# A change to a kernel

A Trainium2 kernel in raw Bass. Each change is traced through the code before it is run; then its result is given, and at the end why.

## The inputs

From the reference program:

~~~python
kernel_name = 'mk_adaln_attn_ffn_d1_seqx_r4_ed4c62'
~~~

The reference program's inputs, by name, type and shape:

~~~text
x: float32 [128, 64, 1024]
itok_B_0_15: int32 [128]
L0_cond_weights: float32 [16, 64, 64]
L0_attn_Wqkv: float32 [1024, 768]
L0_attn_bqkv: float32 [768]
L0_attn_Wo: float32 [256, 1024]
L0_attn_bo: float32 [1024]
L0_cond2_weight: float32 [16, 1024, 1024]
L0_ffn_W: float32 [1024, 1024]
L0_ffn_b: float32 [1024]
L0_ffn_A: float32 [64, 1024]
L0_ffn_B: float32 [1024, 64]
L0_ffn_gate_w: float32 [4, 1024]
L0_ffn_gate_b: float32 [4]
~~~

## The kernel

This version passes the check below. Parts that the changes do not touch are left out, as marked.

~~~python
from contextlib import ExitStack
import concourse.bass as bass
from concourse import mybir
F32, F16, I32 = mybir.dt.float32, mybir.dt.float16, mybir.dt.int32
ALU = mybir.AluOpType
ACT = mybir.ActivationFunctionType
AX = mybir.AxisListType
P = 128
S = 64
T = 1024
K = T // P
DH = 256
NC = 16
R = 64
RANKS = (8, 16, 32, 64)
G4 = len(RANKS)
RG = R + G4
BT = K * S
PT2 = 2 * BT
GR = 2 * PT2
RING = 4
PART = 2
STAGE = 2
UNIT = PART * T
TS = 4
PIECES = ((0, T), (T, T + T // 2), (T + T // 2, 2 * T))
NPC = len(PIECES)
SX = 16.0
SZ = 4.0
SC = 16.0
SW = 256.0
SP = 256.0
SU = 32.0
SO = SZ * SU
SQ = SZ * SC
EXP_SCALE = 1.0 / (SQ * SQ * DH ** 0.5)
MASKED = -1.0e30
B_QK, B_V, B_O, B_F, NBIAS = 0, 4, 6, 14, 22
def wait(eng, sem, i, a, b):
    if isinstance(i, int):
        if a * i + b > 0:
            eng.wait_ge(sem, a * i + b)
    else:
        assert a + b > 0, "the first looped step would wait for nothing: peel it"
        eng.wait_ge(sem, a * i + b)
def build(nc, NB, x_in, ids_in, wc_in, wqkv_in, wo_in, w2_in, w_in, ag_in, bl_in, bias_in, gb_in, out, x1, ws):
    NP = NB // 2
    GA = NP // 2
    IA = GA // 2
    NSL, GB, IB = NP, GA, IA
    assert GA % RING == 0 and NB <= P
    HALF, NLOAD = NB // 2, NC + 1
    UNITS_A, UNITS = NC * TS, NC * TS + K // PART
    assert UNITS_A == NP
    FA = 8 * GA
    ctx = ExitStack()
    with ctx:
        def sb(name, shape, dt):
            return ctx.enter_context(nc.sbuf_tensor(name, shape, dt))
        def sem(name):
            return ctx.enter_context(nc.semaphore(name))
        xr = sb("xr", [P, RING * GR], F32)
        stage = sb("stage", [P, STAGE, PART * T], F32)
        w2 = sb("w2", [P, 2, 2 * K * T], F16)
# ... lines 65 to 70 left out
        NQ = 3 * DH
# ... lines 72 to 81 left out
        zh_flat = sb("zh", [P, 2 * NQ], F16)
        zl_flat = sb("zl", [P, 2 * NQ], F16)
        zh = zh_flat[:, :].rearrange("p (r n) -> p r n", r=2)
        zl = zl_flat[:, :].rearrange("p (r n) -> p r n", r=2)
        qkh = sb("qkh", [P, 4, P], F16)
        qkl = sb("qkl", [P, 4, P], F16)
        wcf = sb("wcf", [P, 4, 2 * P], F32)
        wch = sb("wch", [P, 2, 2 * P], F16)
        wcl = sb("wcl", [P, 2, 2 * P], F16)
# ... lines 91 to 122 left out
        bias = sb("bias", [P, NBIAS], F32)
        biasq = sb("biasq", [P, 6], F32)
# ... lines 125 to 129 left out
        def carve(rows_, n):
            taken[0] += n
            assert taken[0] <= 2 * K * P
            return scratch[0:rows_, taken[0] - n:taken[0]]
        idc_i = sb("idc_i", [P, 1], I32)
        idr_i = sb("idr_i", [P, NB], I32)
# ... lines 136 to 150 left out
        iota_e = sb("iota_e", [P, NC], F32)
        place = sb("place", [P, 1], F32)
        per_c = sb("per_c", [NC, 14], F32)
        E_, CNT, ONE, UPTO, USED = (per_c[:, n:n + 1] for n in range(5))
        START = [per_c[:, 5 + n:6 + n] for n in range(2)]
        VALID = [per_c[:, 7 + n:8 + n] for n in range(2)]
        KEY = [per_c[:, 9 + n:10 + n] for n in range(2)]
        AT = [per_c[:, 11 + n:12 + n] for n in range(2)]
        late = sb("late", [1, 2], F32)
        order = sb("order", [1, NB + NSL + 3 * NLOAD + 2], I32)
        SRC, NEED, COND, STREAM, AFTER = 0, NB, NB + NSL, NB + NSL + NLOAD, NB + NSL + 2 * NLOAD
        BEGIN = AFTER + NLOAD
        S_OWN, S_SLOT, S_COUNT, S_UPTO, S_KEYS, S_ROWKEYS, S_SEGMENTS = 3, 10, 11, 12, 23, 24, 40
        bank = [ctx.enter_context(nc.psum_tensor(f"bank{n}", [P, 512], F32)) for n in range(8)]
        zps = [[bank[0], bank[1]], [bank[2], bank[3]]]
        qkps, chps, wops = bank[4], bank[5], [bank[6], bank[7]]
        c2ps, fps, gps, trps = bank[0:4], [bank[4], bank[5]], bank[6], bank[7]
        mtps = trps[:, 0:P].bitcast(F16)
        s_ids, s_bias, s_gb = sem("ids_loaded"), sem("biases_loaded"), sem("gate_bias_loaded")
        s_x_first = sem("x_of_pair_0_loaded")
        s_unit = [sem(f"weight_unit_{n}_loaded") for n in ("even", "odd")]
        s_wuh, s_wul = sem("unit_piece_hi"), sem("unit_piece_lo")
        s_us = [sem(f"weight_unit_{n}_stored") for n in ("even", "odd")]
        s_pt = [sem(f"condition_part{t}_loaded") for t in range(TS)]
        s_wh, s_wl = sem("weight_hi_made"), sem("weight_lo_made")
        s_cst, s_pm0, s_zero = sem("constants_made"), sem("pool_memsets"), sem("zeros_made")
        s_bq = sem("scaled_biases")
        s_sort, s_sp = sem("sort_step"), sem("sort_products")
        s_order = sem("order_ready")
        s_x, s_slots = [sem("x_even_loaded"), sem("x_odd_loaded")], sem("first_slots_loaded")
        s_st = [sem("x1_even_stored"), sem("x1_odd_stored")]
        s_last = sem("x1_last_stored")
        s_out = [sem("out_even_stored"), sem("out_odd_stored")]
        s_wc = [sem(f"mix{n}_loaded") for n in range(4)]
        s_xh, s_xl = sem("x_hi"), sem("x_lo")
        s_z, s_zh, s_zl = sem("z_done"), sem("z_hi"), sem("z_lo")
        s_wch, s_wcl = sem("mix_hi"), sem("mix_lo")
        s_qk, s_qkh, s_qkl = sem("qk_done"), sem("qk_hi"), sem("qk_lo")
        s_s, s_sm, s_e = sem("scores_done"), sem("scores_masked"), sem("exp_done")
        s_r, s_p = sem("sum_inverted"), sem("probs_ready")
# ... lines 191 to 193 left out
        s_fs = sem("ffn_cross_added")
        s_f, s_ft, s_res = sem("out_chunk_done"), sem("residual_biased"), sem("out_chunk_residual")
        s_turn_sp, s_turn_dve, s_turn_pool = sem("sp_turns"), sem("dve_turns"), sem("pool_turns")
        s_c2, s_tt, s_yf = sem("y_set_done"), sem("y_hilo_copied"), sem("y_summed")
# ... lines 198 to 201 left out
        early = w2[:, 0, :].bitcast(F32)
        chunks = []
        for k in range(K):
            chunks.append((wqkv_in[:, k * NQ:(k + 1) * NQ], early[:, k * NQ:(k + 1) * NQ], wq_h[:, k, :], wq_l[:, k, :]))
        for k in range(2):
            for n in range(0, T, T // 2):
                c = slice(n, n + T // 2)
                at = k * T + n
                chunks.append((wo_in[:, at:at + T // 2], early[:, K * NQ + at:K * NQ + at + T // 2],
                               wo_h[:, k, c], wo_l[:, k, c]))
        chunks.append((ag_in.rearrange("p (k n) -> p k n", k=K), late_f[:, 0:K * RG].rearrange("p (k n) -> p k n", k=K),
                       ag[:, :, 0:RG], ag[:, :, RG:2 * RG]))
        chunks.append((bl_in, late_f[:, T:2 * T], bl_h[:, :], bl_l[:, :]))
        NCH = len(chunks)
        s_chunk = [sem(f"chunk{n}_loaded") for n in range(NCH)]
        def unit_halves(q, final):
            if final is not None:
                return [wf[:, h * K * T + final * UNIT:h * K * T + (final + 1) * UNIT] for h in range(2)]
            return [split_w[:, q % 2, h, :] for h in range(2)]
        def group_cols(g, lo=0, n=GR):
            return xr[:, bass.ds((g % RING) * GR + lo, n)]
        def batch_view(i, q, b):
            v = group_cols(2 * i + q // 2, (q % 2) * PT2 + b * BT, BT)
            return v.rearrange("p (k s) -> p k s", k=K)
        def split_view(q, b, half):
            return xs[:, q % 2, :, half * P + b * S:half * P + (b + 1) * S]
        def chunk_view(g, m):
            return group_cols(g).rearrange("p (b k s) -> p b k s", b=4, k=K)[:, :, m, :]
        def group_before(i, u):
            if u == 1:
                return i, 0
            return None if isinstance(i, int) and i == 0 else (i - 1, 1)
        def out_share(q, n, last):
            if last and q >= 2:
                return [] if q == 2 else [2 * n, 2 * n + 1]
            return [4 * (q % 2) + n]
        def x_ready(eng, i, q, phase_b):
            u = (q // 2) % 2
            n = q // 4
            if phase_b and isinstance(i, int) and i == 0 and q < 2:
                eng.wait_ge(s_slots, 64)
            elif phase_b:
                wait(eng, s_x[u], i, 64, 16 * IA + 64 * (n + u))
            elif isinstance(i, int) and i == 0 and q == 0:
                eng.wait_ge(s_x_first, 16)
            else:
                wait(eng, s_x[u], i, 16, 16 * (n + 1))
        block = ctx.enter_context(nc.Block())
        @block.sync
        def _(sp):
            def load_x(i, u):
                sp.dma_start(group_cols(2 * i + u), x_in[bass.ds(2 * i + u, 1), :, :].rearrange("a p n -> (a p) n")
                             ).then_inc(s_x[u], 16)
            def load_mix(i, q):
                n = q % 4
                wait(sp, s_wcl, i, 4, q - 3)
                sp.sem_inc(s_turn_sp, 1)
                for b in range(2):
                    e = sp.value_load(idr_i[0:1, bass.ds(8 * i + 2 * q + b, 1)], min_val=0, max_val=NC - 1)
                    dst = wcf[b * S:(b + 1) * S, n, :].rearrange("p (t d) -> p t d", t=2)[:, :, b * S:(b + 1) * S]
                    src = wc_in[bass.ds(e, 1), :, :, :].rearrange("a c t d -> (a c) t d")
                    sp.dma_start(dst, src).then_inc(s_wc[n], 16)
            def load_chunk(n):
                src, dst, _, _ = chunks[n]
                sp.dma_start(dst, src).then_inc(s_chunk[n], 16)
            def store_x1(i, u):
                wait(sp, s_res, i, 16, 8 * (u + 1))
                sp.sem_inc(s_turn_sp, 1)
                sp.dma_start(x1[bass.ds(4 * (2 * i + u), 4), :, :].rearrange("b p n -> p b n"),
                             group_cols(2 * i + u).rearrange("p (b n) -> p b n", b=4)).then_inc(s_st[u], 16)
            def load_unit(i, q):
                if isinstance(i, int) and 4 * i + q >= UNITS_A:
                    n = 4 * i + q - UNITS_A
                    src = w_in[:, n * UNIT:(n + 1) * UNIT]
                else:
                    src = w2_in[bass.ds(i, 1), :, q * UNIT:(q + 1) * UNIT].rearrange("a p n -> (a p) n")
                sp.dma_start(stage[:, q % 2, :], src).then_inc(s_unit[q % 2], 16)
            def store_unit(i, q):
                dst = ws[bass.ds(i, 1), :, q, :, :].rearrange("a p h n -> (a p) h n")
                sp.dma_start(dst, split_w[:, q % 2, :, :]).then_inc(s_us[q % 2], 16)
            def unit_turn(i, q, load=True):
                wait(sp, s_wul, i, 4 * NPC, NPC * (q - 1))
                sp.sem_inc(s_turn_sp, 1)
                if q < 2:
                    store_unit(i - 1, q + 2)
                else:
                    store_unit(i, q - 2)
                if load:
                    load_unit(i, q)
            def batches(i, u):
                return [sp.value_load(order[0:1, bass.ds(SRC + 4 * (2 * i + u) + b, 1)], min_val=0, max_val=NB - 1)
                        for b in range(4)]
            sp.dma_start(idr_i[:, :], ids_in.to_broadcast([P, NB])).then_inc(s_ids, 16)
            sp.dma_start(idc_i[0:NB, :], ids_in.rearrange("a b -> b a")).then_inc(s_ids, 16)
            sp.dma_start(group_cols(0, 0, PT2), x_in[0, :, 0:PT2]).then_inc(s_x_first, 16)
            for n in range(2):
                load_chunk(n)
            sp.dma_start(bias[:, :], bias_in).then_inc(s_bias, 16)
            for n in range(2, 5):
                load_chunk(n)
            sp.dma_start(group_cols(0, PT2, PT2), x_in[0, :, PT2:GR]).then_inc(s_x[0], 16)
            sp.wait_ge(s_ids, 32)
            sp.wait_ge(s_zero, 1)
            load_chunk(5)
            load_mix(0, 0)
            for n in range(6, K):
                load_chunk(n)
            load_mix(0, 1)
            for n in range(2):
                sp.sem_inc(s_us[n], 16)
            load_unit(0, 0)
            load_x(0, 1)
            load_unit(0, 1)
            for n in range(K, NCH):
                load_chunk(n)
            for h in range(2):
                sp.dma_start(gb[:, h, :], gb_in.to_broadcast([P, G4])).then_inc(s_gb, 16)
            def body(i, first=False, last=False):
                for u in range(2):
                    if not last:
                        wait(sp, s_st[u], i, 16, 0)
                        sp.sem_inc(s_turn_sp, 1)
                        wait(sp, s_x[u], i, 16, 16)
                        sp.sem_inc(s_turn_sp, 1)
                        load_x(i + 1, u)
# ... lines 327 to 344 left out
            sp.wait_ge(s_order, 1)
            seconds = batches(0, 1)
            sp.wait_ge(s_st[0], 16 * (IA - 1))
            body(IA - 1, last=True)
            last_g = group_cols(GA - 1).rearrange("p (b n) -> p b n", b=4)
            for h in range(2):
                sp.wait_ge(s_res, FA - 4 + 4 * h)
                n = slice(h * BT // 2, (h + 1) * BT // 2)
                sp.dma_start(x1[NB - 4:NB, :, n].rearrange("b p n -> p b n"), last_g[:, :, n]).then_inc(s_last, 16)
            def load_slots(i, u, rs):
                for b, r in enumerate(rs):
                    sp.dma_start(group_cols(2 * i + u, b * BT, BT),
                                 x1[bass.ds(r, 1), :, :].rearrange("a p n -> (a p) n")).then_inc(s_x[u], 16)
            def store_out(i, u):
                rs = batches(i, u)
                wait(sp, s_res, i, 16, FA + 8 * (u + 1))
                sp.sem_inc(s_turn_sp, 1)
                for b, r in enumerate(rs):
                    sp.dma_start(out[bass.ds(r, 1), :, :].rearrange("a p n -> (a p) n"),
                                 group_cols(2 * i + u, b * BT, BT)).then_inc(s_out[u], 16)
            sp.wait_ge(s_st[1], 16 * (IA - 1))
            sp.wait_ge(s_st[0], 16 * IA)
# ... lines 367 to 371 left out
            def body_b(i, first=False, last=False):
                for u in range(2):
                    if not last:
                        rs = batches(i + 1, u)
                        wait(sp, s_out[u], i, 64, 0)
                        sp.sem_inc(s_turn_sp, 1)
                        wait(sp, s_x[u], i, 64, 16 * IA + 64 * u)
                        sp.sem_inc(s_turn_sp, 1)
                        load_slots(i + 1, u, rs)
                    if u == 1:
                        store_out(i, 0)
                    elif not first:
                        store_out(i - 1, 1)
            body_b(0, first=True)
            with sp.Fori(1, IB - 1) as i:
                body_b(i)
            body_b(IB - 1, last=True)
            store_out(IB - 1, 1)
            for u in range(2):
                sp.wait_ge(s_out[u], 64 * IB)
        @block.gpsimd
        def _(pool):
            pool.memset(ident[:, :], 0.0).then_inc(s_pm0, 1)
            pool.memset(ones[:, :], 1.0).then_inc(s_pm0, 1)
            pool.memset(ONE, 1.0).then_inc(s_pm0, 1)
            pool.iota(cols[:, 0:1], pattern=[[0, 1]], base=0, channel_multiplier=1,
                      allow_small_or_imprecise_dtypes=True).then_inc(s_cst, 1)
            pool.iota(iota_e[:, :], pattern=[[1, NC]], base=0, channel_multiplier=0,
                      allow_small_or_imprecise_dtypes=True).then_inc(s_cst, 1)
            pool.iota(iota_s[:, :], pattern=[[1, NB]], base=0, channel_multiplier=0,
                      allow_small_or_imprecise_dtypes=True).then_inc(s_cst, 1)
            pool.iota(E_, pattern=[[0, 1]], base=0, channel_multiplier=1,
                      allow_small_or_imprecise_dtypes=True).then_inc(s_cst, 1)
            pool.wait_ge(s_pm0, 3)
            pool.affine_select(out=lower[:, :], in_=ones[:, 0:NB], compare_op=ALU.is_gt, fill=0.0, base=0,
# ... lines 407 to 419 left out
            def link(ins):
                done[0] += 1
                ins.then_inc(s_sort, 1)
                pool.wait_ge(s_sort, done[0])
            def find_segments():
                pool.wait_ge(s_sort, S_UPTO)
                link(pool.tensor_tensor(START[0], UPTO, CNT, ALU.subtract))
                link(pool.tensor_scalar(USED, CNT, 1.0, None, ALU.min))
# ... lines 428 to 436 left out
            def order_segments():
                pool.wait_ge(s_sort, S_ROWKEYS)
                done[0] = S_ROWKEYS
                for u in range(2):
# ... lines 441 to 449 left out
            def write_order():
                pool.wait_ge(s_sort, S_SEGMENTS + 1)
                done[0] = S_SEGMENTS + 1
                n = NB + 4 * NLOAD
# ... lines 454 to 472 left out
            PACE = 8
# ... lines 474 to 490 left out
            def first_slots():
                rs = [pool.value_load(order[0:1, SRC + b:SRC + b + 1], min_val=0, max_val=NB - 1) for b in range(4)]
                begin_even, begin_last = [pool.value_load(order[0:1, BEGIN + n:BEGIN + n + 1], min_val=1,
                                                          max_val=16 * IA + 33) for n in range(2)]
# ... lines 495 to 500 left out
                pool.sem_inc(s_turn_pool, 1)
                for b, r in enumerate(rs):
                    pool.dma_start(group_cols(0, b * BT, BT),
                                   x1[bass.ds(r, 1), :, :].rearrange("a p n -> (a p) n")).then_inc(s_slots, 16)
            pool.wait_ge(s_wl, K + 4)
            pool.wait_ge(s_order, 1)
            load_condition(0)
# ... lines 508 to 513 left out
        def _(act):
            Copy, Iden = ACT.Copy, ACT.Identity
            def x_hi(i, q, phase_b=False):
                x_ready(act, i, q, phase_b)
                for b in range(2):
                    last = nc.scalar.activation(split_view(q, b, 0), batch_view(i, q, b), Copy, scale=SX)
                last.then_inc(s_xh, 1)
            def mix_hi(i, q):
                wait(act, s_wc[q % 4], i, 32, 32 * (q // 4 + 1))
                wait(act, s_u, i, 4, q - 1)
                nc.scalar.activation(wch[:, q % 2, :], wcf[:, q % 4, :], Copy, scale=SC).then_inc(s_wch, 1)
            def chunk_hi(n):
                _, src, hi, _ = chunks[n]
                act.wait_ge(s_chunk[n], 16)
                nc.scalar.activation(hi, src, Copy, scale=SW).then_inc(s_wh, 1)
            x_hi(0, 0)
            for n in range(K):
                chunk_hi(n)
                if n == 5:
                    mix_hi(0, 0)
                if n == 6:
                    x_hi(0, 1)
            def unit_hi(i, q, pieces, final=None):
                for c in pieces:
                    if c == 0:
                        wait(act, s_unit[q % 2], i, 32, 16 * (q // 2) + 16)
                        if final is None:
                            wait(act, s_us[q % 2], i, 32, 16 * (q // 2))
                    lo, hi = PIECES[c]
                    nc.scalar.activation(unit_halves(q, final)[0][:, lo:hi], stage[:, q % 2, lo:hi], Copy,
                                         scale=SW).then_inc(s_wuh, 1)
            def out_chunks(i, u, ms, phase_b=False):
                n0 = FA if phase_b else 0
                b0 = B_F if phase_b else B_O
                for m in ms:
                    x_ready(act, i, 2 * u + 1, phase_b)
                    split = (NP if phase_b else 0) + 2 * u + 2
                    wait(act, s_xl, i, 4, split)
                    ring = chunk_view(2 * i + u, m)
                    nc.scalar.activation(ring, ring, Iden, bias=bias[:, b0 + m:b0 + m + 1]).then_inc(s_ft, 1)
            def z_hi(i, q):
                wait(act, s_z, i, 4, q + 1)
                for h in range(2):
                    e = nc.scalar.activation(zh[:, q % 2, h * 384:(h + 1) * 384], zps[q % 2][h][:, 0:384], Copy,
                                             scale=SZ / (SX * SW))
                e.then_inc(s_zh, 1)
            def a_step(i, q, last=False):
                u, j = q // 2, q % 2
                before = group_before(i, u)
                def oo(n):
                    if before:
                        out_chunks(*before, out_share(q, n, last))
                    elif n % 2 == 1:
                        chunk_hi(K + 2 * q + n // 2)
                end = last and q == 3
                if end:
                    oo(0)
                else:
                    unit_hi(i, q, (0, 1))
                wait(act, s_qk, i, 4, q + 1)
                for c in range(4):
                    e = nc.scalar.activation(qkh[:, c, :], qkps[:, c * P:(c + 1) * P], Iden, bias=biasq[:, c:c + 1])
                e.then_inc(s_qkh, 1)
                if not end:
                    mix_hi(i, q + 1)
                unit_hi(i, q, (0,) if end else (2,))
                oo(1 if end else 0)
                wait(act, s_sm, i, 4, q + 1)
                nc.scalar.activation(ex[:, :], sm[:, :], ACT.Exp, bias=soft[:, 0:1], scale=-1.0,
                                     accum_out=soft[:, 1:2]).then_inc(s_e, 1)
                if not (last and q >= 2):
                    x_hi(i, q + 2)
                oo(2 if end else 1)
                wait(act, s_t, i, 4, q + 1)
                nc.scalar.copy(pth[:, :], chps[:, 0:P]).then_inc(s_pth, 1)
                if end:
                    unit_hi(i, q, (1,))
                oo(3 if end else 2)
                wait(act, s_u, i, 4, q + 1)
                nc.scalar.activation(uh[:, :], chps[:, 0:P], Copy, scale=SU / (SC * SP)).then_inc(s_uh, 1)
                if end:
                    unit_hi(i, q, (2,))
                else:
                    z_hi(i, q + 1)
                    oo(3)
                wait(act, s_o, i, 4, q + 1)
                for c in range(2):
                    e = nc.scalar.activation(oh[:, u, c, j * P:(j + 1) * P], chps[:, c * P:(c + 1) * P], Iden,
                                             bias=biasq[:, 4 + c:5 + c])
                e.then_inc(s_oh, 1)
            def a_body(i, last=False):
                for q in range(4):
                    a_step(i, q, last)
            act.sem_inc(s_last, 1)
            act.wait_ge(s_bias, 16)
            nc.scalar.activation(biasq[:, 0:4], bias[:, B_QK:B_QK + 4], Copy, scale=SQ).then_inc(s_bq, 1)
            nc.scalar.activation(biasq[:, 4:6], bias[:, B_V:B_V + 2], Copy, scale=SO).then_inc(s_bq, 1)
            act.wait_ge(s_bq, 2)
            z_hi(0, 0)
# ... lines 613 to 617 left out
            def y_set(i, q, t):
                wait(act, s_c2, i, 16, 4 * q + t + 1 + TS)
                wait(act, s_yf, i, 16, 4 * q + t - 1)
                src = c2ps[t][:, :].rearrange("p (m h n) -> p m h n", m=2, h=2)
                nc.scalar.activation(tt[:, t % 2, :, :], src[:, :, 1, :], Copy, scale=1.0 / SW).then_inc(s_tt, 1)
                wait(act, s_yf, i, 16, 4 * q + t + 1)
                nc.scalar.copy(yh[:, q // 2, 2 * t:2 * t + 2, (q % 2) * P:(q % 2 + 1) * P], yf[:, t % 2, :, :]
                               ).then_inc(s_yh, 1)
            def gate_copy(i, q):
                wait(act, s_g, i, 4, q + 1)
                wait(act, s_gs, i, 4, q)
                nc.scalar.copy(gt[:, :], gps[:, RG:2 * RG]).then_inc(s_gt, 1)
            def gate_exp(i, u):
                wait(act, s_dd, i, 2, u + 1)
                nc.scalar.activation(ee[:, :, :], dd[:, :, :], ACT.Exp).then_inc(s_ee, 1)
            def middle_copy(i, u):
                wait(act, s_mt, i, 2, u + 1)
                nc.scalar.copy(mT[:, :], mtps).then_inc(s_mT, 1)
# ... lines 636 to 664 left out
            def b_body(i, first=False, last=False):
                for q in range(4):
                    b_step(i, q, first, last)
# ... lines 668 to 677 left out
        def _(dve):
# ... lines 679 to 684 left out
            def link(ins):
                done[0] += 1
                ins.then_inc(s_sort, 1)
                dve.wait_ge(s_sort, done[0])
            def dve_copy(n, dst, src):
                dve.wait_ge(s_sp, n)
                return v.tensor_copy(dst, src)
# ... lines 692 to 707 left out
            def unit_lo(i, q, pieces, final=None):
                for c in pieces:
                    wait(dve, s_wuh, i, 4 * NPC, NPC * q + c + 1)
                    lo, hi = PIECES[c]
                    high, low = unit_halves(q, final)
                    v.scalar_tensor_tensor(out=low[:, lo:hi], in0=stage[:, q % 2, lo:hi], scalar=SW,
                                           in1=high[:, lo:hi], op0=ALU.mult, op1=ALU.subtract).then_inc(s_wul, 1)
            def x_lo(i, q, b, phase_b=False):
                x_ready(dve, i, q, phase_b)
                wait(dve, s_xh, i, 4, (NP if phase_b else 0) + q + 1)
                e = v.scalar_tensor_tensor(out=split_view(q, b, 1), in0=batch_view(i, q, b), scalar=SX,
                                           in1=split_view(q, b, 0), op0=ALU.mult, op1=ALU.subtract)
                if b == 1:
                    e.then_inc(s_xl, 1)
            def mix_lo(i, q):
                wait(dve, s_wch, i, 4, q + 1)
                v.scalar_tensor_tensor(out=wcl[:, q % 2, :], in0=wcf[:, q % 4, :], scalar=SC, in1=wch[:, q % 2, :],
                                       op0=ALU.mult, op1=ALU.subtract).then_inc(s_wcl, 1)
            def chunk_lo(n):
                _, src, hi, lo = chunks[n]
                dve.wait_ge(s_wh, n + 1)
                v.scalar_tensor_tensor(out=lo, in0=src, scalar=SW, in1=hi, op0=ALU.mult,
                                       op1=ALU.subtract).then_inc(s_wl, 1)
            link(dve_copy(1, CNT, trps[0:NC, 0:1]))
            for b in range(2):
                x_lo(0, 0, b)
            for n in range(K):
                chunk_lo(n)
                if n == 0:
                    link(dve_copy(2, UPTO, trps[0:NC, 0:1]))
                if n == 5:
                    mix_lo(0, 0)
                if n == 6:
                    for b in range(2):
                        x_lo(0, 1, b)
            def residual(i, u, ms, phase_b=False):
                n0 = FA if phase_b else 0
                for m in ms:
                    wait(dve, s_ft, i, 16, n0 + 8 * u + m + 1)
                    wait(dve, s_f, i, 16, n0 + 8 * u + m + 1)
                    ring = chunk_view(2 * i + u, m)
                    if phase_b:
                        cross = fps[m % 2][:, 2 * P:4 * P].rearrange("p (b s) -> p b s", b=4)
                        v.scalar_tensor_tensor(out=ring, in0=cross, scalar=1.0 / (SX * SW), in1=ring,
                                               op0=ALU.mult, op1=ALU.add).then_inc(s_fs, 1)
                        wait(dve, s_fs, i, 16, 8 * u + m + 1)
                    src, scale = (fps, 1.0 / (SX * SW)) if phase_b else (wops, 1.0 / (SO * SW))
                    v.scalar_tensor_tensor(out=ring, in0=src[m % 2][:, 0:2 * P].rearrange("p (b s) -> p b s", b=4),
                                           scalar=scale, in1=ring, op0=ALU.mult, op1=ALU.add).then_inc(s_res, 1)
            def z_lo(i, q):
                wait(dve, s_zh, i, 4, q + 1)
                for h in range(2):
                    c = slice(h * 384, (h + 1) * 384)
                    e = v.scalar_tensor_tensor(out=zl[:, q % 2, c], in0=zps[q % 2][h][:, 0:384],
                                               scalar=SZ / (SX * SW), in1=zh[:, q % 2, c], op0=ALU.mult,
                                               op1=ALU.subtract)
                e.then_inc(s_zl, 1)
            def a_step(i, q, last=False):
                u, j = q // 2, q % 2
                before = group_before(i, u)
                def oo(n):
                    if before:
                        residual(*before, out_share(q, n, last))
                    elif n % 2 == 1:
                        chunk_lo(K + 2 * q + n // 2)
                end = last and q == 3
                if end:
                    oo(0)
                else:
                    unit_lo(i, q, (0, 1))
                wait(dve, s_qkh, i, 4, q + 1)
                for c in range(4):
                    e = v.scalar_tensor_tensor(out=qkl[:, c, :], in0=qkps[:, c * P:(c + 1) * P],
                                               scalar=biasq[:, c:c + 1], in1=qkh[:, c, :], op0=ALU.add,
                                               op1=ALU.subtract)
                e.then_inc(s_qkl, 1)
                if end:
                    unit_lo(i, q, (0,))
                else:
                    mix_lo(i, q + 1)
                oo(1 if end else 0)
                wait(dve, s_s, i, 4, q + 1)
                dve.sem_inc(s_turn_dve, 1)
                v.tensor_tensor_reduce(out=sm[:, :], in0=chps[:, 0:P], in1=mask[:, :], scale=-EXP_SCALE,
                                       scalar=3.0e38, op0=ALU.add, op1=ALU.min,
                                       accum_out=soft[:, 0:1]).then_inc(s_sm, 1)
                wait(dve, s_e, i, 4, q + 1)
                v.reciprocal(soft[:, 2:3], soft[:, 1:2]).then_inc(s_r, 1)
                wait(dve, s_r, i, 4, q + 1)
                v.tensor_scalar(pn[:, :], ex[:, :], soft[:, 2:3], SP, ALU.mult, ALU.mult).then_inc(s_p, 1)
                if not end:
                    unit_lo(i, q, (2,))
                if not (last and q >= 2):
                    x_lo(i, q + 2, 0)
                oo(2 if end else 1)
                wait(dve, s_pth, i, 4, q + 1)
                v.tensor_tensor(ptl[:, :], chps[:, 0:P], pth[:, :], ALU.subtract).then_inc(s_ptl, 1)
                if not (last and q >= 2):
                    x_lo(i, q + 2, 1)
                if end:
                    unit_lo(i, q, (1,))
                oo(3 if end else 2)
                wait(dve, s_uh, i, 4, q + 1)
                v.scalar_tensor_tensor(out=ul[:, :], in0=chps[:, 0:P], scalar=SU / (SC * SP), in1=uh[:, :],
                                       op0=ALU.mult, op1=ALU.subtract).then_inc(s_ul, 1)
                if end:
                    unit_lo(i, q, (2,))
                else:
                    z_lo(i, q + 1)
                    oo(3)
                wait(dve, s_oh, i, 4, q + 1)
                for c in range(2):
                    e = v.scalar_tensor_tensor(out=ol[:, u, c, j * P:(j + 1) * P], in0=chps[:, c * P:(c + 1) * P],
                                               scalar=biasq[:, 4 + c:5 + c], in1=oh[:, u, c, j * P:(j + 1) * P],
                                               op0=ALU.add, op1=ALU.subtract)
                e.then_inc(s_ol, 1)
            def a_body(i, last=False):
                for q in range(4):
                    a_step(i, q, last)
            z_lo(0, 0)
            dve_copy(3, row_keys[:, :], trps[0:NC, 0:2 * NC]).then_inc(s_sort, 1)
            a_step(0, 0)
            dve_copy(4, rows[:, :], trps[0:1, 0:NB + 4 * NLOAD + NSL]).then_inc(s_sort, 1)
            for q in range(1, 4):
                a_step(0, q)
# ... lines 833 to 837 left out
            def y_set(i, q, t):
                wait(dve, s_yl, i, 16, 4 * q + t - 1)
                wait(dve, s_tt, i, 16, 4 * q + t + 1)
                src = c2ps[t][:, :].rearrange("p (m h n) -> p m h n", m=2, h=2)
                v.scalar_tensor_tensor(out=yf[:, t % 2, :, :], in0=src[:, :, 0, :], scalar=1.0 / SW, in1=tt[:, t % 2, :, :],
                                       op0=ALU.mult, op1=ALU.add).then_inc(s_yf, 1)
                wait(dve, s_yh, i, 16, 4 * q + t + 1)
                c = slice((q % 2) * P, (q % 2 + 1) * P)
                v.tensor_tensor(yl[:, q // 2, 2 * t:2 * t + 2, c], yf[:, t % 2, :, :], yh[:, q // 2, 2 * t:2 * t + 2, c],
                                ALU.subtract).then_inc(s_yl, 1)
            def gate_sum(i, q):
                wait(dve, s_gt, i, 4, q + 1)
                v.tensor_tensor(gs[:, q % 2, :], gps[:, 0:RG], gt[:, :], ALU.add).then_inc(s_gs, 1)
            STEPS = 12
            def gating(i, u, part):
                n = [0 if part == 1 else 5]
                def link(ins):
                    n[0] += 1
                    ins.then_inc(s_chain, 1)
                    wait(dve, s_chain, i, 2 * STEPS, u * STEPS + n[0])
# ... lines 858 to 920 left out
            def b_body(i, first=False, last=False):
                for q in range(4):
                    b_step(i, q, first, last)
# ... lines 924 to 934 left out
        def _(pe):
            mm = nc.tensor.matmul
            def three(dst, pairs):
                n = len(pairs)
                for k, (ah, al, bh, bl) in enumerate(pairs):
                    mm(dst, ah, bh, start=(k == 0), stop=False)
                    mm(dst, ah, bl, start=False, stop=False)
                    e = mm(dst, al, bh, start=False, stop=(k == n - 1))
                return e
            def sort_counts():
                pe.wait_ge(s_cst, 9)
                pe.wait_ge(s_sort, S_OWN)
                mm(trps[0:NC, 0:1], own[0:NB, :], ones[0:NB, 0:1], start=True, stop=True).then_inc(s_sp, 1)
            def sort_upto():
                pe.wait_ge(s_sort, S_COUNT)
                mm(trps[0:NC, 0:1], tri[:, NC:2 * NC], CNT, start=True, stop=True).then_inc(s_sp, 1)
            def sort_keys():
                pe.wait_ge(s_sort, S_KEYS)
                mm(trps[0:NC, 0:2 * NC], ones[0:NC, 0:NC], diag[:, :], start=True, stop=True).then_inc(s_sp, 1)
            def sort_rows():
                pe.wait_ge(s_sort, S_SEGMENTS)
                mm(trps[0:1, 0:NB], cols[0:NB, 0:1], hot[0:NB, :], start=True, stop=True)
                for r, by in enumerate(((E_, E_), (None, ONE), START, (ONE, ONE))):
                    dst = trps[0:1, NB + r * NLOAD:NB + (r + 1) * NLOAD]
                    for u in range(2):
                        if by[u] is not None:
                            mm(dst, by[u], load_hot[u], start=(u == 0 or by[0] is None), stop=(u == 1))
                dst = trps[0:1, NB + 4 * NLOAD:NB + 4 * NLOAD + NSL]
                for u in range(2):
                    last = mm(dst, ONE, begun[u], start=(u == 0), stop=(u == 1))
                last.then_inc(s_sp, 1)
            def z_part(i, q, ks, start_up=False):
                if ks[0] == 0:
                    wait(pe, s_xl, i, 4, q + 1)
                    wait(pe, s_zl, i, 4, q - 1)
                for k in ks:
                    if start_up:
                        pe.wait_ge(s_wl, k + 1)
                    a, b = xs[:, q % 2, k, 0:P], xs[:, q % 2, k, P:2 * P]
                    for lhs, rhs in ((a, wq_h), (a, wq_l), (b, wq_h)):
                        for h in range(2):
                            e = mm(zps[q % 2][h][:, 0:384], lhs, rhs[:, k, h * 384:(h + 1) * 384],
                                   start=(k == 0 and lhs is a and rhs is wq_h),
                                   stop=(k == K - 1 and lhs is b))
                if ks[-1] == K - 1:
                    e.then_inc(s_z, 1)
            def out_products(i, u, ms):
                wait(pe, s_ol, i, 4, 2 * u + 2)
                for m in ms:
                    wait(pe, s_res, i, 16, 8 * u + m - 1)
                    c = slice(m * P, (m + 1) * P)
                    three(wops[m % 2][:, 0:2 * P],
                          [(wo_h[:, d, c], wo_l[:, d, c], oh[:, u, d, :], ol[:, u, d, :]) for d in range(2)]
                          ).then_inc(s_f, 1)
            def a_step(i, q, last=False):
                u, j = q // 2, q % 2
                more = not (last and q == 3)
                zz = (lambda *ks: z_part(i, q + 1, ks)) if more else (lambda *ks: None)
                r = q % 2
                before = group_before(i, u)
                def oo(n):
                    if before:
                        out_products(*before, out_share(q, n, last))
                zz(0, 1)
                if not more:
                    oo(0)
                wait(pe, s_zl, i, 4, q + 1)
                wait(pe, s_wcl, i, 4, q + 1)
                for c in range(4):
                    d = slice(c * P, (c + 1) * P)
                    e = three(qkps[:, d], [(zh[:, r, d], zl[:, r, d], wch[:, r, 0:P], wcl[:, r, 0:P])])
                e.then_inc(s_qk, 1)
                if not more:
                    pe.wait_ge(s_z, NP)
                    pe.sem_inc(s_c2, TS - 1)
                zz(2, 3)
                oo(0 if more else 1)
                wait(pe, s_qkl, i, 4, q + 1)
                wait(pe, s_ol, i, 4, q)
                three(chps[:, 0:P], [(qkh[:, c, :], qkl[:, c, :], qkh[:, 2 + c, :], qkl[:, 2 + c, :])
                                     for c in range(2)]).then_inc(s_s, 1)
                zz(4, 5)
                oo(1 if more else 2)
                wait(pe, s_p, i, 4, q + 1)
                nc.tensor.transpose(chps[:, 0:P], pn[:, :], ident[:, :]).then_inc(s_t, 1)
                zz(6)
                oo(2 if more else 3)
                wait(pe, s_ptl, i, 4, q + 1)
                three(chps[:, 0:P], [(wch[:, r, P:2 * P], wcl[:, r, P:2 * P], pth[:, :], ptl[:, :])]).then_inc(s_u, 1)
                zz(7)
                if more:
                    oo(3)
                wait(pe, s_ul, i, 4, q + 1)
                for c in range(2):
                    d = slice(2 * DH + c * P, 2 * DH + (c + 1) * P)
                    e = three(chps[:, c * P:(c + 1) * P], [(zh[:, r, d], zl[:, r, d], uh[:, :], ul[:, :])])
                e.then_inc(s_o, 1)
            def a_body(i, last=False):
                for q in range(4):
                    a_step(i, q, last)
            sort_counts()
            sort_upto()
            z_part(0, 0, range(K), start_up=True)
            sort_keys()
            a_step(0, 0)
            sort_rows()
            a_step(0, 1)
            pe.wait_ge(s_wl, K + 4)
            pe.wait_ge(s_sort, S_SEGMENTS + 1)
            a_step(0, 2)
            a_step(0, 3)
            with pe.Fori(1, IA - 1) as i:
                a_body(i)
            a_body(IA - 1, last=True)
            out_products(IA - 1, 1, range(K))
            def cond_set(i, q, t, need):
                pe.wait_ge(s_pt[t], 16 * need)
                wait(pe, s_yf, i, 16, 4 * q + t - 3)
                x_pair = xs[:, q % 2, :, :]
                for m in range(2):
                    y_m = c2ps[t][:, m * 2 * P:(m + 1) * 2 * P]
                    for b in range(2):
                        hi, lo = (w2v[:, b, t, h, :].rearrange("p (k n) -> p k n", k=K) for h in range(2))
                        c = slice(m * P, (m + 1) * P)
                        at = slice(b * S, (b + 1) * S)
                        both = y_m.rearrange("p (l n) -> p l n", l=2)[:, :, at]
                        for k in range(K):
                            x_k = x_pair[:, k, :].rearrange("p (l n) -> p l n", l=2)[:, :, at]
                            mm(both, hi[:, k, c], x_k, start=(k == 0), stop=False)
                        for k in range(K):
                            e = mm(y_m[:, at], lo[:, k, c], x_pair[:, k, at], start=False, stop=(k == K - 1))
                e.then_inc(s_c2, 1)
            def gate(i, q):
                u, c = q // 2, slice((q % 2) * P, (q % 2 + 1) * P)
                wait(pe, s_yl, i, 16, 4 * q + 4)
                wait(pe, s_gs, i, 4, q)
                if isinstance(i, int) and i == 0 and q == 0:
                    pe.wait_ge(s_wl, NCH)
                for k in range(K):
                    mm(gps[:, 0:2 * RG], yh[:, u, k, c], ag[:, k, :], start=(k == 0), stop=False)
                for k in range(K):
                    e = mm(gps[:, 0:RG], yl[:, u, k, c], ag[:, k, 0:RG], start=False, stop=(k == K - 1))
                e.then_inc(s_g, 1)
            def transposes(i, u):
                wait(pe, s_m, i, 4, 2 * u + 2)
                for h in range(2):
                    e = nc.tensor.transpose(mtps[:, h * P:(h + 1) * P], mhl[:, h, :], ident16[:, :])
                e.then_inc(s_mt, 1)
            def ffn_main(i, u, m):
                if isinstance(i, int) and i == 0 and u == 0 and m == 0:
                    pe.wait_ge(s_wul, NPC * UNITS)
                wait(pe, s_res, i, 16, FA + 8 * u + m - 1)
                c = slice(m * P, (m + 1) * P)
                for k in range(K):
                    mm(fps[m % 2][:, :], wf_h[:, k, c], yhl[:, u, k, :], start=(k == 0), stop=False)
                for k in range(K):
                    mm(fps[m % 2][:, 0:2 * P], wf_l[:, k, c], yh[:, u, k, :], start=False, stop=False)
            def ffn_lora(i, u, m):
                wait(pe, s_mT, i, 2, u + 1)
                c = slice(m * P, (m + 1) * P)
                dst = fps[m % 2][:, 0:2 * P]
                mm(dst, bl_h[:, c], mT[:, :], start=False, stop=False)
                mm(dst, bl_l[:, c], mT[:, :], start=False, stop=True).then_inc(s_f, 1)
            def ffn(i, u, ms):
                for m in ms:
                    ffn_main(i, u, m)
                    ffn_lora(i, u, m)
# ... lines 1102 to 1118 left out
            def b_body(i, first=False):
                for q in range(4):
                    b_step(i, q, first)
            pe.wait_ge(s_order, 1)
            pe.wait_ge(s_res, FA)
            pe.sem_inc(s_c2, 1)
            for i in range(IB):
# ... lines 1126 to 1133 left out
def kernel(x, itok_B_0_15, L0_cond_weights, L0_attn_Wqkv, L0_attn_bqkv, L0_attn_Wo, L0_attn_bo, L0_cond2_weight,
# ... lines 1135 to 1140 left out
    NB = x.shape[0]
    def chunked(w):
        return np.ascontiguousarray(w.reshape(-1, P, w.shape[1]).transpose(1, 0, 2).reshape(P, -1))
    wc = a["L0_cond_weights"]
    bias = np.concatenate([a[n].reshape(-1, P).T for n in ("L0_attn_bqkv", "L0_attn_bo", "L0_ffn_b")], axis=1)
# ... lines 1146 to 1161 left out
    args = {n: nc.dram_tensor(n, v.shape, mybir.dt.from_np(v.dtype), kind="ExternalInput").ap()
            for n, v in arrays.items()}
    out = nc.dram_tensor("out", [NB, P, BT], F32, kind="ExternalOutput").ap()
    x1 = nc.dram_tensor("x1", [NB, P, BT], F32, kind="Internal").ap()
    ws = nc.dram_tensor("ws", [NC, P, TS, 2, K * T // TS], mybir.dt.float16, kind="Internal").ap()
# ... lines 1167 to 1171 left out
~~~

## The check

Each version is built for the chip and then run in the instruction-level simulator with its race detector on. The run must end, and the outputs must be finite and agree with the reference within bounds. A version can fail by a data race, a semaphore race, a deadlock, NaN or inf, wrong values, a read of memory that it has not written, or a refusal by the build. The simulator fills memory that was never written with NaN and refuses most reads of bytes that still belong to an earlier tile.

## Change 1, to the kernel above

~~~diff
--- before.py
+++ after.py
@@ -25,6 +25,7 @@
 TS = 4
 PIECES = ((0, T), (T, T + T // 2), (T + T // 2, 2 * T))
 NPC = len(PIECES)
+TAIL = ((0, 4), (4, 6), (6, 8))
 SX = 16.0
 SZ = 4.0
 SC = 16.0
@@ -299,13 +300,13 @@
             sp.dma_start(bias[:, :], bias_in).then_inc(s_bias, 16)
             for n in range(2, 5):
                 load_chunk(n)
-            sp.dma_start(group_cols(0, PT2, PT2), x_in[0, :, PT2:GR]).then_inc(s_x[0], 16)
             sp.wait_ge(s_ids, 32)
             sp.wait_ge(s_zero, 1)
             load_chunk(5)
             load_mix(0, 0)
             for n in range(6, K):
                 load_chunk(n)
+            sp.dma_start(group_cols(0, PT2, PT2), x_in[0, :, PT2:GR]).then_inc(s_x[0], 16)
             load_mix(0, 1)
             for n in range(2):
                 sp.sem_inc(s_us[n], 16)
@@ -386,9 +387,14 @@
             with sp.Fori(1, IB - 1) as i:
                 body_b(i)
             body_b(IB - 1, last=True)
-            store_out(IB - 1, 1)
-            for u in range(2):
-                sp.wait_ge(s_out[u], 64 * IB)
+            rs = batches(IB - 1, 1)
+            for lo, hi in TAIL:
+                sp.wait_ge(s_res, FA + 16 * IB - K + hi)
+                for b, r in enumerate(rs):
+                    sp.dma_start(out[bass.ds(r, 1), :, lo * S:hi * S].rearrange("a p n -> (a p) n"),
+                                 group_cols(GB - 1, b * BT + lo * S, (hi - lo) * S)).then_inc(s_out[1], 16)
+            sp.wait_ge(s_out[0], 64 * IB)
+            sp.wait_ge(s_out[1], 64 * (IB - 1 + len(TAIL)))
         @block.gpsimd
         def _(pool):
             pool.memset(ident[:, :], 0.0).then_inc(s_pm0, 1)
@@ -529,10 +535,8 @@
             x_hi(0, 0)
             for n in range(K):
                 chunk_hi(n)
-                if n == 5:
-                    mix_hi(0, 0)
-                if n == 6:
-                    x_hi(0, 1)
+            mix_hi(0, 0)
+            x_hi(0, 1)
             def unit_hi(i, q, pieces, final=None):
                 for c in pieces:
                     if c == 0:
@@ -572,8 +576,8 @@
                     unit_hi(i, q, (0, 1))
                 wait(act, s_qk, i, 4, q + 1)
                 for c in range(4):
-                    e = nc.scalar.activation(qkh[:, c, :], qkps[:, c * P:(c + 1) * P], Iden, bias=biasq[:, c:c + 1])
-                e.then_inc(s_qkh, 1)
+                    nc.scalar.activation(qkh[:, c, :], qkps[:, c * P:(c + 1) * P], Iden, bias=biasq[:, c:c + 1]
+                                         ).then_inc(s_qkh, 1)
                 if not end:
                     mix_hi(i, q + 1)
                 unit_hi(i, q, (0,) if end else (2,))
@@ -735,11 +739,9 @@
                 chunk_lo(n)
                 if n == 0:
                     link(dve_copy(2, UPTO, trps[0:NC, 0:1]))
-                if n == 5:
-                    mix_lo(0, 0)
-                if n == 6:
-                    for b in range(2):
-                        x_lo(0, 1, b)
+            mix_lo(0, 0)
+            for b in range(2):
+                x_lo(0, 1, b)
             def residual(i, u, ms, phase_b=False):
                 n0 = FA if phase_b else 0
                 for m in ms:
@@ -775,8 +777,8 @@
                     oo(0)
                 else:
                     unit_lo(i, q, (0, 1))
-                wait(dve, s_qkh, i, 4, q + 1)
                 for c in range(4):
+                    wait(dve, s_qkh, i, 16, 4 * q + c + 1)
                     e = v.scalar_tensor_tensor(out=qkl[:, c, :], in0=qkps[:, c * P:(c + 1) * P],
                                                scalar=biasq[:, c:c + 1], in1=qkh[:, c, :], op0=ALU.add,
                                                op1=ALU.subtract)
@@ -980,6 +982,9 @@
                     e.then_inc(s_z, 1)
             def out_products(i, u, ms):
                 wait(pe, s_ol, i, 4, 2 * u + 2)
+                if isinstance(i, int) and i == 0 and u == 0 and 0 in ms:
+                    pe.wait_ge(s_wl, K + 4)
+                    pe.wait_ge(s_sort, S_SEGMENTS + 1)
                 for m in ms:
                     wait(pe, s_res, i, 16, 8 * u + m - 1)
                     c = slice(m * P, (m + 1) * P)
@@ -1039,8 +1044,6 @@
             a_step(0, 0)
             sort_rows()
             a_step(0, 1)
-            pe.wait_ge(s_wl, K + 4)
-            pe.wait_ge(s_sort, S_SEGMENTS + 1)
             a_step(0, 2)
             a_step(0, 3)
             with pe.Fori(1, IA - 1) as i:
~~~

### Trace

1. Hunks in order.
 - (a) `TAIL` is added: column ranges (0,4), (4,6), (6,8).
 - (b) SP: the load of pair 1's x (second half of ring slot 0, semaphore `s_x[0]`) moves below chunks 6 and 7.
 - (c) SP tail: the last `store_out` becomes three column pieces of four DMAs each. It touches `s_res`, `s_out[1]`, `xr` and `out`.
 - (d) ACT: `mix_hi(0, 0)` and `x_hi(0, 1)` move behind all eight `chunk_hi`.
 - (e) ACT: `s_qkh` is incremented per column block, not once per step.
 - (f) DVE: the same move for `mix_lo(0, 0)` and `x_lo(0, 1, b)`.
 - (g) DVE: the wait on `s_qkh` moves into the loop over c. It touches `qkps` = `bank[4]`, `qkh` and `qkl`.
 - (h) PE: the waits on `s_wl` and `s_sort` move from before `a_step(0, 2)` into `out_products`.

2. (b) Who reads these bytes first? `x_hi(0, 1)` calls `x_ready(act, 0, 1, False)`: u=0, n=0, so it waits for `s_x[0]` ≥ 16. `x_lo(0, 1, b)` waits for the same value. The next increment of `s_x[0]` comes from `load_x(1, 0)`, which is preceded by `wait(sp, s_x[u], i, 16, 16)`, that is 16, when it is reached through `body`. The calls of `body` in the first trips are left out. The printed guard keeps the two loads apart on the semaphore, and moving the first later on the same SP queue leaves it ahead of `body`. Closed.

3. (d) and (f) Can the new order make a cycle? SP issues chunks 0 to 4, waits for `s_ids` and `s_zero`, then issues chunk 5, mix 0, chunks 6 and 7, x of pair 1 and mix 1. `load_mix(0, q)` waits for q-3, not positive, so for nothing. ACT's chunks 0 to 7 need `s_chunk[n]` only. `mix_hi(0, 0)` needs `s_wc[0]` ≥ 32 and `s_u` ≥ -1, which is no wait. DVE's `chunk_lo(n)` needs `s_wh` ≥ n+1. `mix_lo(0, 0)` needs `s_wch` ≥ 1 and `x_lo(0, 1, b)` needs `s_xh` ≥ 2, both produced by ACT without a DVE wait in between. PE's `z_part(0, 0)` needs `s_xl` ≥ 1, given by `x_lo(0, 0, b)` before the chunks. `a_step(0, 0)` then needs `s_xl` ≥ 2 and `s_wcl` ≥ 1, which still precede DVE's `z_lo(0, 0)`. No edge points backwards.

4. (c) Do the counts fit? Phase A leaves `s_res` at FA. In phase B residual m of group u in step i brings it to FA + 16i + 8u + m + 1, as the matching `s_f` and `s_ft` waits use. For i = IB-1, u=1, the first hi blocks are finished at FA + 16·IB - 8 + hi. The diff writes `FA + 16 * IB - K + hi` with K=8: offsets -4, -2, 0. All `s_res` increments come from DVE, a strict FIFO, and each is attached to the producing instruction.

5. Columns: `chunk_view` places block m of batch b at b·256·2 = b·512 + 64m, and the new view starts at `b * BT + lo * S` with BT=512 and S=64. Widths are 256, 128 and 128 elements. `GB - 1` equals 2(IB-1)+1, the old group. While SP reads columns lo..hi, DVE and ACT write later blocks, at disjoint bytes. On the DRAM side, slicing n before merging an axis of size 1 with p is the form `load_unit` already has in `w2_in[bass.ds(i, 1), :, q * UNIT:...]`. `rs` comes from `batches(IB - 1, 1)`, the indices `store_out` loaded.

6. `s_out[1]`: IB-1 earlier stores give 64 each; the last gives 12·16 = 192. The final wait of 64·(IB-1+3) is the full total. The waits in `body_b` end at 64·(IB-2) in step IB-2, before any tail DMA is issued. The dropped `sem_inc(s_turn_sp, 1)` has no printed waiter. Parts of the kernel are left out, so this is confined to the printed lines.

7. (h) First use of `wo_h` and of `bank[7]` as `wops[1]`: in `a_step(0, 2)`, `group_before(0, 1)` gives (0, 0) and `out_share(2, 0)` gives [0]. So the first `out_products` call has i=0, u=0, ms=[0], and the new `if` fires before any product. The part of that step run earlier is `zz(0, 1)`, the `qkps` products in `bank[4]` and `zz(2, 3)`, in banks 2, 3 and 4; none reads `wo_h` or writes bank 7. `s_wl` reaches K+4 with `chunk_lo(K + 3)` in DVE's `a_step(0, 1)`, which does not need PE's step 2. `dve_copy(4, rows...)` comes after DVE's `a_step(0, 0)` and gives step S_SEGMENTS+1. The moved waits cover what they covered.

8. (e) and (g), counts. Four increments per step and 16 per body: at i=0, q=0 the waits are 1, 2, 3, 4; at q=3 they are 13..16; at i=1, q=0 they are 17..20. Each `qkh` block is therefore written before DVE subtracts it. `s_qkl` rises after the fourth DVE block, which waited for the fourth ACT block, so PE still sees all of `qkh` before `s_s`, and PE's next write of `qkps` remains behind both readers. As values and semaphores this is sound.

9. The bank: `qkps` is `bank[4]`, `[P, 512]` in F32, 2048 bytes per partition, all of one bank. ACT's block c reads `qkps[:, c * P:(c + 1) * P]`, and DVE's block c reads the same slice through `in0`. Is DVE's read of block 0 ordered against ACT's read of block 1? Before, `wait(dve, s_qkh, i, 4, q + 1)` stood behind the increment on the fourth ACT instruction, so all ACT reads finished first. Now `s_qkh` = 1 releases DVE after block 0 while ACT goes directly to block 1. ACT has no wait between its four instructions, and DVE none on blocks 1 to 3 before its first read.

10. Do disjoint columns save it? The Trainium skill's page on PSUM says that two different engines on one bank × 32-partition quadrant at once raise `PSUM_COLLISION`, ScalarE reads against VectorE reads included, also at disjoint columns of the bank. All four quadrants are shared here. The overlap is realistic: each operation streams 128 columns plus fixed latency, so DVE's block 0 has about the length of ACT's block 1. In some steps DVE may still be in `unit_lo` and arrive late, but nothing forces that.

11. Do other shared-bank pairs in the printed code run like this? `z_hi`, `oh`, `pth`, `uh`, `tt` and `gt` each increment after ACT's last read of the bank, and only then does DVE read it. The `qkps` pair is the exception made by this change. A detector that only counts pairs with a write would let it through, since both accesses are reads; the printed text does not settle how read pairs are treated.

12. Weighing: the tail store, moved loads, reordered start-up and moved PE waits all close. The one fault is the unordered access of ACT and DVE to `bank[4]` in every phase A step, first in `a_step(0, 0)`. Values would be right without the collision, so the expected failure is a PSUM bank conflict, with a remaining chance that read against read is not reported.

Verdict before the run: it fails with a data race (chance of passing: 40 in 100).

### Result

The version failed with a data race.

~~~text
PsumBankConflict: PSUM bank conflict (core 0): DVE READ(bank4) and the earlier Activation READ(bank4) both use PSUM bank 4, partitions 0-31, and nothing orders them: the earlier instruction is Activation instruction #23 and engine DVE is only synchronized with Activation instructions through #20.
Prior Instruction I-3565 : ACT Activation out=[dt.float16@qkh_set+384:[[512, 128], [1, 128]]] in=[dt.float32@bank4_set+384:[[512, 128], [1, 128]], dt.float32@biasq_set+3:[[6, 128], [1, 1]], 1, 0] func=ActivationFunctionType.Identity  update:S[qk_hi]++1
Current Instruction I-5056 : DVE TensorScalarPtr wait:S[qk_hi]>=1 out=[dt.float16@qkl_set:[[512, 128], [1, 128]]] in=[dt.float32@bank4_set:[[512, 128], [1, 128]], dt.float32@biasq_set:[[6, 128], [1, 1]], dt.float16@qkh_set:[[512, 128], [1, 128]]] op0=AluOpType.add reverse0=False op1=AluOpType.subtract reverse1=False apply_transpose=False is_tensor_scalar_addr=False is_scalar_tensor_tensor=True is_tensor_tensor_scan=False negate_second_output=False 
~~~

## Trying a fix

Steps 9 and 10 found it: DVE's I-5056, released at `qk_hi`>=1, is ordered only through Activation #20; Activation #23 (I-3565, offset 384, block 3) reads `bank4` unordered. DVE must wait for the fourth count; no other printed pair repeats this.

~~~diff
--- before.py
+++ after.py
@@ -778,6 +778,6 @@
                 else:
                     unit_lo(i, q, (0, 1))
+                wait(dve, s_qkh, i, 16, 4 * q + 4)
                 for c in range(4):
-                    wait(dve, s_qkh, i, 16, 4 * q + c + 1)
                     e = v.scalar_tensor_tensor(out=qkl[:, c, :], in0=qkps[:, c * P:(c + 1) * P],
                                                scalar=biasq[:, c:c + 1], in1=qkh[:, c, :], op0=ALU.add,
~~~

The wait for 16i + 4q + 4 counts all four ACT instructions of the step, so every ACT read of `bank[4]` precedes DVE's first. ACT's next increments come a step later, behind DVE's `s_sm`, so no uncounted increment races. No cycle appears, because ACT's four blocks need nothing from these DVE operations. The remaining risk is a fault hidden behind this early stop, in the tail store or the moved start-up waits. Chance of passing: 88 in 100.

The patched version passed the check.

The run confirms that ordering DVE behind ACT's fourth read of `bank[4]` clears the check; the patched version was not run on a chip. The patch cures the fault and gives up the block-wise overlap that (e) and (g) set out to add. The first three `s_qkh` increments of a step now have no printed wait of their own. The moved loads, waits and tail store passed only together, so no hunk is proven alone.

## Why change 1 failed

The rule comes from the Trainium skill's PSUM page: ScalarE and VectorE reads of one bank and quadrant at once collide, disjoint columns included. Before the change, the single increment on ACT's last read kept DVE out. The page measured error 1004 and wrong read data, so a chip run of the failing version can be expected to end with that error, and mostly with wrong data, when the reads overlap; this kernel on a chip is not run.

The trace in hindsight. The forecast was right, and steps 9 and 10 decided it. The result settles the doubt of step 11: the detector does report a pair of reads. The counts of step 8 are right for the failing version. The pass of the patched version fits steps 2 to 7, which closed the other hunks. Step 10's remark on the relative length of the two operations is an estimate, not measured. Steps 2 and 6 cover only printed lines, since part of the SP program is left out.

To carry over. When a semaphore between two of TensorE, ScalarE and VectorE is split into finer increments over a PSUM tensor, check that the first engine's remaining accesses are in a different bank or quadrant from the second engine's, or are ordered against them, even where both engines only read and the columns are disjoint.
